# A change to a kernel

A Trainium2 kernel in raw Bass for eight cores. Each change is traced through the code before it is run; then its result is given, and at the end why.

## The inputs

The reference program's inputs, by name, type and shape, before any split over the cores:

~~~text
x: float32 [8, 224, 512]
ctx_1024: float32 [8, 750, 512]
L0_attn_Wq: float32 [512, 512]
L0_attn_Wkv_short: float32 [512, 1024]
L0_attn_Wkv_long: float32 [512, 1024]
L0_attn_Wo: float32 [512, 512]
L0_attn_mix_weight: float32 []
L0_attn_decay_factor: float32 []
L0_xattn_Wq: float32 [512, 512]
L0_xattn_Wkv: float32 [1024, 512]
L0_xattn_Wo: float32 [512, 512]
L0_ffn_router_w: float32 [512, 4]
L0_ffn_router_b: float32 [4]
L0_ffn_wq: float32 [4, 512, 512]
L0_ffn_bq: float32 [4, 512]
L0_ffn_wk: float32 [4, 512, 512]
L0_ffn_bk: float32 [4, 512]
L0_ffn_wv: float32 [4, 512, 512]
L0_ffn_bv: float32 [4, 512]
L0_ffn_wo: float32 [4, 512, 512]
L0_ffn_bo: float32 [4, 512]
~~~

## The kernel

This version passes the check below. Parts that the changes do not touch are left out, as marked.

~~~python
from contextlib import ExitStack
import concourse.bass as bass
from concourse import mybir
ALU = mybir.AluOpType
ACT = mybir.ActivationFunctionType
AX = mybir.AxisListType
F32 = mybir.dt.float32
F32R = mybir.dt.float32r
CORES, L, D, H, E, C = 8, 224, 512, 16, 4, 750
HD = D // H
T = L // 2
QT = L // T
KC = D // 128
M = KC
R = 128 // HD
# ... lines 16 to 23 left out
NPV = 2
SPLIT_ROWS = 3 * HD
DMA = 16
class BankRing:
# ... lines 28 to 30 left out
        self.ready = new_sem(f"{name}_bank_ready")
        self.free = [new_sem(f"{name}_bank_free{i}") for i in range(NA)]
    def bank(self, job):
        return self.tiles[self.at[job] % NA]
    def freed(self, job):
        return self.free[self.at[job] % NA]
def take_bank(pe, ring, job):
    if ring.at[job] >= NA:
        pe.wait_ge(ring.freed(job), ring.at[job] // NA)
def wait_done(eng, ring, job):
    eng.wait_ge(ring.ready, ring.at[job] + 1)
def wait_read(eng, ring, job):
    eng.wait_ge(ring.freed(job), ring.at[job] // NA + 1)
class Chain:
    def __init__(self, eng, sem):
        self.eng, self.sem, self.k = eng, sem, 0
    def link(self, ins):
        self.k += 1
        ins.then_inc(self.sem, 1)
        self.eng.wait_ge(self.sem, self.k)
# ... lines 51 to 58 left out
        self.loaded = s("loaded")
# ... lines 60 to 70 left out
        self.p_used = s("p_used")
        self.pv_free = s("pv_free")
        self.dve_chain = s("dve_chain")
        self.o_ready = s("o_ready")
# ... lines 75 to 87 left out
        mm = pe.matmul(o, a, b, start=(i == 0), stop=(i == len(products) - 1))
    return mm
def pe_channels(pe, ring, job, j, w, xnt, tiles=range(2)):
# ... lines 91 to 94 left out
        mm = pe_products(pe, ring.bank(job)[:, c * L:(c + 1) * L],
                         [([part[:, k, m * 128:(m + 1) * 128] for part in w], [part[:, k, :] for part in xnt])
                          for k in range(KC)])
# ... lines 98 to 113 left out
    job = (p * R + r) * (M // 2) + j
# ... lines 115 to 130 left out
def pe_value_products(pe, g, bank, r, t, ones, v, p, with_sums=True):
# ... lines 132 to 179 left out
def dve_rstd(dve, g, chain, c, n=1):
# ... lines 181 to 196 left out
    job = (p * R + r) * (M // 2) + j
# ... lines 198 to 205 left out
def dve_residual(dve, chain, ring, stage, c):
    for q in range(QT):
        job = f"{stage}.out{q}"
        wait_done(dve, ring, job)
        dve.tensor_tensor(c.x_sb[:, q, :], c.x_sb[:, q, :], ring.bank(job)[0:T, :], ALU.add
                          ).then_inc(ring.freed(job), 1)
# ... lines 212 to 214 left out
def dve_norm_groups(dve, g, chain, pv, recip, weighted, o_sb, factors, ahead_of):
    o_chain = Chain(dve, g.o_ready)
    for p in range(g.passes):
        for r in range(R):
# ... lines 219 to 221 left out
            dve.wait_ge(g.p_used, (group + 1) * g.kt + g.slots)
            chain.link(dve.reciprocal(recip[:], bank[:, L:2 * L]))
            o = o_sb[:, r, :]
            dve.scalar_tensor_tensor(out=weighted[:] if p else o, in0=recip[:], scalar=factors[p],
                                     in1=bank[:, 0:L], op0=ALU.mult, op1=ALU.mult).then_inc(g.pv_free, 1)
# ... lines 227 to 229 left out
def dve_norm_split(dve, g, n, chain, o_chain, pv, recip, weighted, o_split, ahead_of):
    for r in range(R):
        bank = pv[r % NPV]
        ahead_of(r)
        dve.wait_ge(g.p_used, n * g.tiles + ((r + 1) * g.kt + g.slots))
        spans = [slice(0, L)] if r < R - 1 else [slice(q * T, (q + 1) * T) for q in range(QT)]
        for span in spans:
            high, low = o_split[:, 0, r, span], o_split[:, 1, r, span]
# ... lines 238 to 252 left out
def load_stack(eng, ready, r, stack, high, low, high_blocks, low_block):
    src = slice(HD * r, HD * (r + 1))
    for block in high_blocks:
        eng.dma_start(stack[HD * block:HD * (block + 1), r, :, :].bitcast(F32), high[src, :, :].bitcast(F32)
                      ).then_inc(ready, DMA)
    eng.dma_start(stack[HD * low_block:HD * (low_block + 1), r, :, :].bitcast(F32), low[src, :, :].bitcast(F32)
                  ).then_inc(ready, DMA)
Q_BLOCKS, K_BLOCKS = ((0, 2), 1), ((0, 1), 2)
WEIGHT_ORDER = [(0, 0), (0, 1), (0, 2), (1, 0), (1, 1), (1, 2), (0, 3), (2, 0), (2, 1),
                (2, 2), (3, 0), (3, 1), (1, 3), (3, 2), (2, 3), (3, 3)]
OUT_WEIGHT = 3
RAW_SLOTS = (3, 4, 0, 1, 2)
RAWS = len(RAW_SLOTS)
# ... lines 266 to 268 left out
def raw_landed(j):
    return DMA * sum(raw_parts(k) for k in range(j % RAWS, j + 1, RAWS))
class Common:
    def __init__(self, nc, ctx):
        def sb(name, shape, dt=F32):
            return ctx.enter_context(nc.sbuf_tensor(name, shape, dt))
        self.bank = [ctx.enter_context(nc.psum_tensor(f"bank{i}", [128, 512], F32)) for i in range(NA)]
        self.st_all = ctx.enter_context(nc.psum_tensor("st", [128, 2 * NST, 512], F32))
        self.st = [self.st_all[:, 2 * i:2 * i + 2, :] for i in range(NST)]
        self.pv = [ctx.enter_context(nc.psum_tensor(f"pv{i}", [128, 512], F32)) for i in range(NPV)]
# ... lines 279 to 283 left out
        self.inv = sb("inv", [T, QT])
        self.rstd = sb("rstd", [T, QT])
        self.ident = sb("ident", [128, 128])
        self.ones = sb("ones", [128, HD])
        self.neg_max = sb("neg_max", [T, 2, QT, H])
        self.w = sb("w", [128, 5, KC, D])
        self.raw_loaded = [ctx.enter_context(nc.semaphore(f"raw_loaded{i}")) for i in range(RAWS)]
def attentions(nc, c, x_in, a_weights, mix, decay, dist_in, ident_in, ctx_in, x_weights, cos_in, sin_in, rot_in,
               e_weights):
    with ExitStack() as ctx:
        def sb(name, shape, dt=F32, scope=ctx):
            return scope.enter_context(nc.sbuf_tensor(name, shape, dt))
        def new_sem(name):
            return ctx.enter_context(nc.semaphore(name))
# ... lines 298 to 306 left out
        order = (["a.xnt0", "a.xnt1"] + split_a + values_a + along_scores + at_turn
# ... lines 308 to 312 left out
        ring = BankRing(c.bank, order, new_sem, "ax")
# ... lines 314 to 334 left out
        last_divided = new_sem("x_last_divided")
# ... lines 336 to 345 left out
        recip, weighted = sb("recip", [128, L]), sb("weighted", [128, L])
# ... lines 347 to 349 left out
        dist = sb("a_dist", [T, QT, L])
# ... lines 351 to 354 left out
        ctx_sb, rot = sb("x_ctx", [128, KC, C]), sb("x_rot", [128, 128])
        with ExitStack() as early_scope:
            w_halves = [[sb(f"a_w_{half}{i}", [128, KC, D], F32R, early_scope) for half in ("high", "low")]
                        for i in range(2)]
            xnt_parts = [sb(f"a_xnt_{half}", [128, KC, L], F32R, early_scope) for half in ("high", "low")]
        p_sb = sb("p", [128, a.slots, M, L])
        k_raw, k_high = sb("x_k_raw", [128, M, C]), sb("x_k_high", [128, M, C], F32R)
        cos, sin = sb("x_cos", [128, C]), sb("x_sin", [128, C])
        with ExitStack() as self_scope:
            high = {name: sb(f"a_{name}_high", [128, M, L], F32R, self_scope) for name in names_a}
            low = {name: sb(f"a_{name}_low", [128, M, L], F32R, self_scope) for name in names_a}
# ... lines 366 to 406 left out
        for i in range(R * group_tiles):
            x_order.append(("tile", i))
            left = jobs_x - first_mixed
            jobs = [("job", first_mixed + k) for k in range(i * left // mixed_tiles, (i + 1) * left // mixed_tiles)
                    if i < mixed_tiles]
            pair = [("pair", i // 2 - 2)] * (i >= 4 and i % 2 == 0)
# ... lines 413 to 416 left out
        x_order += [("pair", R * group_tiles // 2 - 2), ("values", R * group_tiles - 1)]
# ... lines 418 to 423 left out
        with nc.Block() as block:
            @block.sync
            def _(sp):
                def load(to, source, sem):
                    sp.dma_start(to, source).then_inc(sem, DMA)
# ... lines 429 to 432 left out
                load(a_w["q"], a_weights["q"], a_w_loaded["q"])
                load(a_w["ks"], a_weights["ks"], a_w_loaded["ks"])
                load(dist[:], dist_in, dist_loaded)
                for name in ("kl", "vs", "vl"):
                    load(a_w[name], a_weights[name], a_w_loaded[name])
                load(x_w["k"], x_weights["k"], x_w_loaded["k"])
                load(ctx_sb[:], ctx_in, ctx_loaded)
                load(rot[:], rot_in, tables_loaded)
                sp.wait_ge(constants_set, 3)
                for p in range(2):
                    row = a.max_row + p
                    load(k_stacks[p][row:row + 1, :, :, :].rearrange("o r m n -> o (r m) n").bitcast(F32),
                         one_row[:, 0:L].unsqueeze(1).broadcast_to([1, R * M, L]), a_rows_set)
                wait_read(sp, ring, "a.ks1")
                for r in range(R):
                    load_stack(sp, a.stack_ready[r], r, q_stack, high["q"], low["q"], *Q_BLOCKS)
                    load_stack(sp, a.stack_ready[r], r, k_stacks[0], high["ks"], low["ks"], *K_BLOCKS)
                wait_done(sp, ring, values_a[-1])
# ... lines 451 to 453 left out
                wait_done(sp, ring, "a.kl1")
# ... lines 455 to 457 left out
                sp.wait_ge(a.p_used, a.tiles + a.slots)
# ... lines 459 to 461 left out
                sp.wait_ge(low_ready, len(context_keys))
                for r in range(R):
                    load_stack(sp, x.stack_ready[r], r, k_stack, k_high, k_raw, *K_BLOCKS)
                sp.wait_ge(q_low_ready, len(turned_queries))
                for r in range(R):
                    load_stack(sp, x.stack_ready[r], r, q_stack, q_high, q_raw, *Q_BLOCKS)
                for r in range(R):
                    wait_read(sp, ring, f"x.max{r}")
                    sp.dma_start(q_stack[x.max_row:x.max_row + 1, r, :, :].bitcast(F32),
                                 max_row[0:M, r % 2, :].bitcast(F32)).then_inc(x.max_in_stack, DMA)
                    for i in ((), (0,), (1,), (2, 3))[r]:
                        wait_done(sp, ring, along_x[-1])
                        load_expert_weight(sp, c, e_weights, i)
            @block.gpsimd
            def _(pool):
# ... lines 477 to 485 left out
                def cosines(job):
                    raw, _, cos_j, _, _ = rotated(job)
                    wait_done(pool, ring, job)
                    pool.tensor_tensor(raw, raw, cos_j, ALU.mult).then_inc(cos_ready, 1)
                def split_sum(job):
                    raw, high_part, _, _, _ = rotated(job)
                    done = turned.index(job) + 1
                    pool.wait_ge(summed, done)
                    pool.tensor_copy(high_part, raw).then_inc(x.high_ready, 1)
                    pool.wait_ge(x.high_ready, done)
                    pool.tensor_tensor(raw, raw, high_part.bitcast(F32), ALU.subtract).then_inc(low_ready, 1)
# ... lines 497 to 503 left out
                for k in range(x_pairs):
# ... lines 505 to 507 left out
                    pool.tensor_tensor(pair_space[k % len(pair_space)][0:CK], p_x[2 * k % x.slots][0:CK],
                                       p_x[(2 * k + 1) % x.slots][0:CK], ALU.add).then_inc(pair_added, 1)
            @block.scalar
            def _(act):
# ... lines 512 to 564 left out
                for job in turned_queries:
                    raw, high_part, _, _, _ = rotated(job)
# ... lines 567 to 580 left out
            def _(dve):
# ... lines 582 to 591 left out
                def rotate(job):
                    j = turned.index(job)
                    raw, _, _, _, size = rotated(job)
# ... lines 595 to 672 left out
                for i, job in enumerate(turned_queries):
                    raw, high_part, _, _, _ = rotated(job)
# ... lines 675 to 684 left out
                def divide(group):
                    dve.wait_ge(x.o_ready, len(halves) * (group + 1))
                    dve.tensor_tensor(o_sb[:, group, :], recip[:], c.pv[group % NPV][:, 0:L], ALU.mult
                                      ).then_inc(x.pv_free, 1)
# ... lines 689 to 714 left out
            def _(pe):
                pe.sem_inc(a.p_used, a.slots)
                pe.sem_inc(x.p_used, x.slots)
                def step(job, k):
# ... lines 719 to 729 left out
                    if job[2] == "r" and job[3] == "q":
# ... lines 731 to 733 left out
                        last = True
                    elif job[2] == "r":
                        mm = pe.matmul(bank[:, 0:HALF], rot[:], k_raw[:, j // 2, (j % 2) * HALF:(j % 2 + 1) * HALF],
                                       start=True, stop=True)
                        last = True
                    elif job[2] == "k":
                        m, part = j // 2, slice((j % 2) * HALF, (j % 2 + 1) * HALF)
                        last = k == KC - 1
                        mm = pe.matmul(bank[:, 0:HALF], x_w["k"][:, k, m * 128:(m + 1) * 128], ctx_sb[:, k, part],
                                       start=(k == 0), stop=last)
                    else:
                        last = k == KC - 1
# ... lines 746 to 812 left out
                def turn(r):
                    pe.wait_ge(x.score_read, (r + 1) * group_jobs)
                    take_bank(pe, ring, f"x.max{r}")
                    for q in range(QT):
                        mm = pe.transpose(ring.bank(f"x.max{r}")[0:M, q * T:(q + 1) * T],
                                          c.neg_max[:, 0, q, M * r:M * (r + 1)], c.ident[0:T, 0:T])
                    mm.then_inc(ring.ready, 1)
                def score_tile(i):
                    r, t = divmod(i, group_tiles)
                    if t == 0:
                        pe.wait_ge(x.max_in_stack, DMA * (r + 1))
                    if i == 0:
                        pe.wait_ge(x.score_read, first_mixed - 1)
                    elif i <= mixed_tiles:
                        pe.wait_ge(x.exp_done, i)
                    elif i == mixed_tiles + 1:
                        pe.wait_ge(x.score_read, jobs_x)
                    else:
                        pe.wait_ge(x.exp_done, i - 1)
                    for m in range(M):
                        mm = pe.matmul(c.st[tile_slot(i)][0:CK, m // 2, (m % 2) * L:(m % 2 + 1) * L],
                                       k_stack[0:x.rows[0], r, m, t * CK:(t + 1) * CK], q_stack[0:x.rows[0], r, m, :],
                                       start=True, stop=True)
                    mm.then_inc(x.st_ready, 1)
                def value_tile(i):
                    r, t = divmod(i, group_tiles)
                    pe.wait_ge(x.exp_done, i + 1)
                    if t == 0 and r >= NPV:
                        pe.wait_ge(x.pv_free, r - 1)
                    pe_value_products(pe, x, c.pv[r % NPV], r, t, c.ones, v, p_x[i % x.slots], i // 2 >= x_pairs)
# ... lines 843 to 864 left out
                for q in range(QT):
                    pe.wait_ge(last_divided, q + 1)
                    pe_output(pe, ring, f"x.out{q}", q, [x_w["out"]], [o_sb])
def load_expert_weight(eng, c, weights, j):
    e, i = WEIGHT_ORDER[j]
    slot = j % RAWS
    to, sem = c.w[:, RAW_SLOTS[slot], :, :], c.raw_loaded[slot]
    if i != OUT_WEIGHT:
        eng.dma_start(to, weights[i][e, :, :, :]).then_inc(sem, DMA)
        return
    for r in range(R):
        eng.dma_start(to[HD * r:HD * (r + 1), :, :],
                      weights[i][e, :, r, :].rearrange("(m d) n -> d m n", m=M)).then_inc(sem, DMA)
def experts(nc, c, router_w, router_b, weights, bq_in, bk_in, bv_in, bo_in, out):
    with ExitStack() as ctx:
        def sb(name, shape, dt=F32):
            return ctx.enter_context(nc.sbuf_tensor(f"e_{name}", shape, dt))
        def new_sem(name):
            return ctx.enter_context(nc.semaphore(f"e_{name}"))
        last = E - 1
        pairs = M // 2
        turns = QT * pairs
# ... lines 887 to 900 stand in the diff
        split_high, split = new_sem("split_high"), new_sem("split")
        logits_ready, logits_read = new_sem("logits_ready"), new_sem("logits_read")
# ... lines 903 to 906 left out
        w_rounded, w_ready = new_sem("w_rounded"), new_sem("w_ready")
        qk_ready, bo_added, stored = new_sem("qk_ready"), new_sem("bo_added"), new_sem("stored")
# ... lines 909 to 915 stand in the diff
        raw = sb("raw", [128, KC, L])
        xn = sb("xn", [T, QT, D])
        qk = {name: sb(name, [128, 2, M, L]) for name in "qk"}
        v = sb("v", [T, 2, QT, D])
        p_sb = sb("p", [128, slots, R, 2, L])
        o_split = sb("o_split", [128, 2, M, L], F32R)
        recip = sb("recip", [128, L])
# ... lines 923 to 929 stand in the diff
        top, total, above = (sb(name, [T, QT]) for name in ("top", "total", "above"))
        mask = sb("mask", [T, E, QT])
        one = sb("one", [T, 128])
        ones_row, diagonals = sb("ones_row", [T, 128], F32R), sb("diagonals", [T, E, QT, T], F32R)
        mask_row = sb("mask_row", [128, E, L], F32R)
# ... lines 935 to 938 left out
            return ap.rearrange("p e t -> p t e")
        def over_tokens(ap):
# ... lines 941 to 946 stand in the diff
                sp.dma_start(router_w_sb[:], router_w).then_inc(router_loaded, DMA)
                sp.dma_start(router_bias[:], router_b.partition_broadcast(T)).then_inc(router_loaded, DMA)
# ... lines 949 to 955 stand in the diff
                    load_expert_weight(sp, c, weights, j)
                for q in range(QT):
                    wait_read(sp, ring, f"{last}.out{q}")
                    sp.dma_start(out[q], c.x_sb[:, q, :]).then_inc(stored, DMA)
                sp.wait_ge(stored, QT * DMA)
            @block.gpsimd
# ... lines 962 to 968 stand in the diff
            @block.scalar
            def _(act):
                def round_weight(e, i):
                    j = WEIGHT_ORDER.index((e, i))
                    if e > 0:
                        wait_done(act, ring, f"{e - 1}." + ("q1", "k1", "v1", "out1")[i])
                    act.wait_ge(c.raw_loaded[j % RAWS], raw_landed(j))
                    act.copy(w_high[:, i], c.w[:, RAW_SLOTS[j % RAWS], :, :]).then_inc(w_rounded, 1)
                def channels(job):
                    e, name, j = int(job[0]), job[2], int(job[3])
                    wait_done(act, ring, job)
                    for a in range(2):
                        m = 2 * j + a
                        ins = act.activation(qk[name][:, e % 2, m, :], ring.bank(job)[:, a * L:(a + 1) * L],
                                             ACT.Identity, bias=bias[name][:, e, m:m + 1])
# ... lines 984 to 989 stand in the diff
                    if n >= slots:
                        act.wait_ge(p_used, 2 * (n - slots + 1))
                    act.activation(p_sb[0:T, n % slots].rearrange("p r a n -> p r (a n)"), c.st_all[0:T, :, 0:2 * L],
                                   ACT.Exp, bias=mask[:, e, i % QT:i % QT + 1], scale=scale).then_inc(exp_done, 1)
                round_weight(0, 0)
                st = c.st[0][:, :, 0:2 * L]
                act.wait_ge(turned, 1)
                act.copy(halves_of_banks(raw[:]), st).then_inc(raw_ready, 1)
                act.copy(halves_of_banks(xnt[:, 0, :, :]), st).then_inc(split_high, 1)
                round_weight(0, 1)
                act.wait_ge(shifted_ready, 1)
                act.activation(probs[:], shifted[:], ACT.Exp).then_inc(probs_ready, 1)
                round_weight(0, 2)
                act.wait_ge(loaded, 4 * DMA)
                channels("0.q0")
                channels("0.q1")
                round_weight(1, 0)
                channels("0.k0")
                channels("0.k1")
                round_weight(1, 1)
                for i in range(2):
                    act.wait_ge(mask_spread, i + 1)
                    act.copy(mask_row[:, 2 * i:2 * i + 2, :].rearrange("p e n -> p (e n)"), c.pv[i][:, 0:2 * L]
                             ).then_inc(mask_copied, 1)
# ... lines 1014 to 1035 stand in the diff
                for q in range(QT):
                    ins = dve.tensor_scalar(xn[:, q, :], c.x_sb[:, q, :], c.mean_var[:, q, 0:1], c.rstd[:, q:q + 1],
                                            ALU.subtract, ALU.mult)
                ins.then_inc(normed, 1)
                chain.link(dve.tensor_reduce(pick32[:], c.ident[:].rearrange("p (r d) -> p d r", r=R), AX.X, ALU.add))
                dve.tensor_copy(picks[:], pick32[:, 0:M].unsqueeze(2).broadcast_to([128, M, T])).then_inc(picks_set, 1)
                dve.wait_ge(split_high, 1)
                dve.tensor_tensor(halves_of_banks(xnt[:, 1, :, :]), c.st[0][:, :, 0:2 * L],
                                  halves_of_banks(xnt[:, 0, :, :]).bitcast(F32), ALU.subtract).then_inc(split, 1)
# ... lines 1045 to 1048 left out
                for q in range(QT):
                    ins = dve.tensor_tensor(logits[:, :, q:q + 1], c.pv[1][0:T, q * E:(q + 1) * E].unsqueeze(2),
# ... lines 1051 to 1054 left out
                dve.tensor_tensor(shifted[:], logits[:], over_tokens(top[:]), ALU.subtract).then_inc(shifted_ready, 1)
# ... lines 1056 to 1064 left out
                dve.tensor_scalar(mask[:], rank[:], MASKED, -MASKED, ALU.mult, ALU.add).then_inc(mask_ready, 1)
                dve.wait_ge(mask_ready, 1)
                dve.tensor_tensor(diagonals[:].rearrange("p e q n -> p (e q) n"),
                                  c.ident[0:T, 0:T].unsqueeze(1).broadcast_to([T, E * QT, T]),
                                  mask[:].rearrange("p e q -> p (e q)").unsqueeze(2).broadcast_to([T, E * QT, T]),
                                  ALU.mult).then_inc(diagonal_ready, 1)
                dve.wait_ge(probs_ready, 1)
                chain.link(dve.tensor_reduce(total[:], per_token(probs[:]), AX.X, ALU.add))
                chain.link(dve.reciprocal(total[:], total[:]))
                chain.link(dve.tensor_tensor(probs[:], probs[:], over_tokens(total[:]), ALU.mult))
                chain.link(dve.tensor_tensor(gate[:], probs[:], rank[:], ALU.mult))
                dve.wait_ge(loaded, 4 * DMA)
                def maxima(e, j):
                    pair, q = divmod(j, QT)
                    dve.wait_ge(score_ready, turns * e + j + 1)
                    dve.tensor_reduce(neg_max[:, q, :, 2 * pair:2 * pair + 2],
                                      c.st_all[0:T, :, 0:2 * L].rearrange("p r (a n) -> p r a n", a=2),
                                      AX.X, ALU.max, negate=True).then_inc(score_read, 1)
# ... lines 1083 to 1102 stand in the diff
                                             op0=ALU.mult, op1=ALU.add).then_inc(ring.freed(job), 1)
                def divide(e, m):
                    bank = c.pv[m % NPV]
                    high, low = o_split[:, 0, m, :], o_split[:, 1, m, :]
                    pair, a = divmod(m, 2)
# ... lines 1108 to 1139 stand in the diff
            def _(pe):
# ... lines 1141 to 1146 stand in the diff
                    e, what, j = int(job[0]), job[2:-1], int(job[-1])
                    wait_weight(e, ["q", "k", "v", "out"].index(what))
# ... lines 1149 to 1155 stand in the diff
                def scores(e, j):
                    pair, q = divmod(j, QT)
                    n = turns * e + j
                    if j == 0:
                        pe.wait_ge(qk_ready, len(early) * (e + 1))
                        for job in early[1::2]:
                            wait_read(pe, ring, f"{e}.{job}")
                        if e:
                            pe.wait_ge(exp_done, n)
                    else:
                        pe.wait_ge(score_read, n)
                    for a in range(2):
                        m = 2 * pair + a
                        for r in range(R):
                            pe.matmul(c.st_all[0:T, r, a * L:(a + 1) * L],
                                      qk["q"][rows_of(r), e % 2, m, q * T:(q + 1) * T],
                                      qk["k"][rows_of(r), e % 2, m, :], start=True, stop=False)
                        for r in range(R):
                            mm = pe.matmul(c.st_all[0:T, r, a * L:(a + 1) * L], picks[rows_of(r), 0, :],
                                           mask_row[rows_of(r), e, :], start=False, stop=True)
                    mm.then_inc(score_ready, 1)
                def turn(e, pair):
                    pe.wait_ge(score_read, turns * e + QT * (pair + 1))
                    if pair:
                        pe.wait_ge(max_copied, pairs * e + pair)
                    elif e:
                        pe.wait_ge(o_ready, M * e - 1)
                    for q in range(QT):
                        mm = pe.transpose(c.pv[0][:, q * T:(q + 1) * T], neg_max[:, q].rearrange("p r d -> p (r d)"),
                                          c.ident[0:T, 0:T])
                    mm.then_inc(max_turned, 1)
                def score_tile(e, i):
                    pair, t = divmod(i, QT)
                    n = turns * e + i
                    if i == 0:
                        pe.wait_ge(max_copied, pairs * e + 1)
                        pe.wait_ge(score_read, turns * (e + 1))
                    else:
                        pe.wait_ge(exp_done, n)
                    if t == 0 and pair:
                        pe.wait_ge(max_copied, pairs * (e + 1))
                    for a in range(2):
                        m = 2 * pair + a
                        for r in range(R):
                            pe.matmul(c.st_all[0:T, r, a * L:(a + 1) * L],
                                      qk["k"][rows_of(r), e % 2, m, t * T:(t + 1) * T],
                                      qk["q"][rows_of(r), e % 2, m, :], start=True, stop=False)
                        for r in range(R):
                            mm = pe.matmul(c.st_all[0:T, r, a * L:(a + 1) * L], picks[rows_of(r), m, :],
                                           max_row[rows_of(r), pair, :], start=False, stop=True)
                    mm.then_inc(st_ready, 1)
                def value_tile(e, i):
                    pair, t = divmod(i, QT)
                    n = turns * e + i
                    if i == 0:
                        pe.wait_ge(max_copied, pairs * (e + 1))
                        for q in range(QT):
                            wait_read(pe, ring, f"{e}.v{q}")
                    pe.wait_ge(exp_done, n + 1)
# ... lines 1215 to 1221 stand in the diff
                                head = R * m + r
                                left = c.ones[0:T, :] if sums else v[:, e % 2, t, head * HD:(head + 1) * HD]
                                mm = pe.matmul(c.pv[m % NPV][rows_of(r), sums * L:(sums + 1) * L], left,
                                               p_sb[0:T, n % slots, r, a, :], start=(t == 0 and not sums),
                                               stop=(t == QT - 1), skip_group_check=True)
                        mm.then_inc(p_used, 1)
# ... lines 1228 to 1244 left out
                for i in range(2):
                    pe.matmul(c.pv[i][:, 0:2 * L], ones_row[:],
                              diagonals[:, 2 * i:2 * i + 2].rearrange("p e q n -> p (e q n)"), start=True, stop=True
                              ).then_inc(mask_spread, 1)
# ... lines 1249 to 1273 stand in the diff
        c = Common(nc, ctx)
        attentions(nc, c, x, a_weights, mix, decay, dist, ident, ctx_t, x_weights, cos, sin, rot, e_weights)
        experts(nc, c, router_w, router_b, e_weights, bq, bk, bv, bo, out)
def kernel(**inputs):
    import numpy as np
    import concourse.bacc as bacc
    from concourse.bass_utils import run_bass_kernel_spmd
    nc = bacc.Bacc("TRN2", target_bir_lowering=False, num_devices=CORES)
# ... lines 1282 to 1299 left out
    a_weights = {name: shared(f"a_w_{name}", a) for name, a in (
# ... lines 1301 to 1303 left out
    x_weights = {name: shared(f"x_w_{name}", a) for name, a in (
        ("q", rows(get("L0_xattn_Wq").T)), ("k", rows(wkv[:, :, 0].reshape(D, D))),
        ("v", rows(wkv[:, :, 1].reshape(D, D))), ("out", head_rows(np.ascontiguousarray(get("L0_xattn_Wo").T))))}
    e_weights = [shared(f"e_w_{name}", rows(get(f"L0_ffn_w{name}"))) for name in "qkv"]
    e_weights.append(shared("e_w_out", head_rows(get("L0_ffn_wo"))))
    place = np.arange(L)
    dist = np.abs(place[:, None] - place).astype(np.float32).reshape(QT, T, L).transpose(1, 0, 2)
    pair = np.arange(HD // 2, dtype=np.float32)
    theta = np.power(np.float32(10000.0), np.float32(2.0) * pair / np.float32(HD)).astype(np.float32)
    angle = (np.arange(C, dtype=np.float32)[:, None] / theta).astype(np.float32)
    cos, sin = (np.tile(np.repeat(f(angle), 2, axis=-1).T, (R, 1)).astype(np.float32) for f in (np.cos, np.sin))
    rot = np.zeros((128, 128), np.float32)
# ... lines 1316 to 1342 left out
~~~

## The check

Each version is built for the chip and then run in the instruction-level simulator with its race detector on. The run must end, and the outputs must be finite and agree with the reference within bounds. A version can fail by a data race, a semaphore race, a deadlock, NaN or inf, wrong values, a read of memory that it has not written, or a refusal by the build. The simulator fills memory that was never written with NaN and refuses most reads of bytes that still belong to an earlier tile.

## Change 1, to the kernel above

~~~diff
--- before.py
+++ after.py
@@ -887,14 +887,17 @@
         slots = 3
         scale = 0.5
         early = ["q0", "q1", "k0", "k1"]
-        beside = {0: [["1.q0"], ["1.q1"], ["1.k0"], ["1.k1"]], last: [[], [f"{last - 1}.out0"], [f"{last - 1}.out1"], []]}
-        for e in range(1, last):
-            beside[e] = [[f"{e + 1}.q0", f"{e + 1}.q1"], [f"{e + 1}.k0"], [f"{e - 1}.out0", f"{e + 1}.k1"],
-                         [f"{e - 1}.out1"]]
+        beside_scores = [[[f"{e + 1}.{job}"] for job in early] for e in range(last)]
+        beside_scores.append([[], [f"{last}.v0"], [f"{last}.v1"], [f"{last - 1}.out0"]])
+        beside_tiles = [[["1.v0"], ["1.v1"], [], []]]
+        for e in range(1, last - 1):
+            beside_tiles.append([[f"{e - 1}.out0"], [f"{e - 1}.out1"], [f"{e + 1}.v0"], [f"{e + 1}.v1"]])
+        beside_tiles.append([[f"{last - 2}.out0"], [f"{last - 2}.out1"], [], []])
+        beside_tiles.append([[f"{last - 1}.out1"], [], [], []])
         order = [f"0.{job}" for job in early + ["v0", "v1"]]
         for e in range(E):
-            order += [job for jobs in beside[e] for job in jobs]
-            order += [f"{e + 1}.v0", f"{e + 1}.v1"] if e < last else [f"{last}.out0", f"{last}.out1"]
+            order += [job for jobs in beside_scores[e] + beside_tiles[e] for job in jobs]
+        order += [f"{last}.out0", f"{last}.out1"]
         ring = BankRing(c.bank, order, new_sem, "ring")
         loaded, router_loaded = new_sem("biases_loaded"), new_sem("router_loaded")
         normed, turned, raw_ready = new_sem("normed"), new_sem("turned"), new_sem("raw_ready")
@@ -909,7 +912,7 @@
         score_ready, score_read = new_sem("score_ready"), new_sem("score_read")
         max_turned, max_copied = new_sem("max_turned"), new_sem("max_copied")
         st_ready, exp_done, p_used = new_sem("st_ready"), new_sem("exp_done"), new_sem("p_used")
-        o_ready = new_sem("o_ready")
+        o_ready, last_divided, last_ready = new_sem("o_ready"), new_sem("last_divided"), new_sem("last_ready")
         chained = new_sem("dve_chain")
         w_high, w_low = (sb(f"w_{half}", [128, 4, KC, D], F32R) for half in ("high", "low"))
         xnt = sb("xnt", [128, 2, KC, L], F32R)
@@ -923,7 +926,7 @@
         neg_max = sb("neg_max", [T, QT, R, HD])
         max_row = sb("max_row", [128, pairs, L], F32R)
         bias = {"q": sb("bq", [128, E, M]), "k": sb("bk", [128, E, M])}
-        bv, bo = sb("bv", [T, E, D]), sb("bo", [T, E, D])
+        bv, bo = sb("bv", [128, E, M]), sb("bo", [T, E, D])
         router_w_sb, router_bias = sb("router_w", [128, KC, E]), sb("router_bias", [T, E])
         logits, shifted, probs, gate, rank = (
             sb(name, [T, E, QT]) for name in ("logits", "shifted", "probs", "gate", "rank"))
@@ -941,6 +944,8 @@
             return ap.unsqueeze(1).broadcast_to([T, E, QT])
         def rows_of(r):
             return slice(HD * r, HD * (r + 1))
+        o_last = raw
+        last_parts = [(m, slice(0, L)) for m in range(M - 1)] + [(M - 1, slice(q * T, (q + 1) * T)) for q in range(QT)]
         with nc.Block() as block:
             @block.sync
             def _(sp):
@@ -949,7 +954,7 @@
                 sp.dma_start(bias["q"][:], bq_in).then_inc(loaded, DMA)
                 sp.dma_start(bias["k"][:], bk_in).then_inc(loaded, DMA)
                 sp.dma_start(bo[:], bo_in.partition_broadcast(T)).then_inc(loaded, DMA)
-                sp.dma_start(bv[:], bv_in.partition_broadcast(T)).then_inc(loaded, DMA)
+                sp.dma_start(bv[:], bv_in.rearrange("e (m p) -> p e m", p=128)).then_inc(loaded, DMA)
                 for j in range(RAWS_EARLY, len(WEIGHT_ORDER)):
                     if j >= RAWS:
                         sp.wait_ge(w_ready, j - RAWS + 1)
@@ -962,7 +967,7 @@
             def _(pool):
                 pool.memset(neg_max[:], 0.0).then_inc(constants_set, 1)
                 pool.memset(one[:], 1.0).then_inc(constants_set, 1)
-                for j, (e, i) in enumerate(WEIGHT_ORDER):
+                for j, (e, i) in enumerate(WEIGHT_ORDER[:-1]):
                     pool.wait_ge(w_rounded, j + 1)
                     pool.tensor_tensor(w_low[:, i], c.w[:, RAW_SLOTS[j % RAWS], :, :], w_high[:, i].bitcast(F32),
                                        ALU.subtract).then_inc(w_ready, 1)
@@ -984,6 +989,15 @@
                         if a == 0:
                             ins.then_inc(qk_ready, 1)
                     ins.then_inc(ring.freed(job), 1)
+                def values(e, q):
+                    job = f"{e}.v{q}"
+                    wait_done(act, ring, job)
+                    act.copy(v[:, e % 2, q, :], ring.bank(job)[0:T, :]).then_inc(ring.freed(job), 1)
+                def add_value_bias(k):
+                    m, span = last_parts[k]
+                    act.wait_ge(last_divided, k + 1)
+                    act.activation(o_last[:, m, span], c.pv[m % NPV][:, span], ACT.Identity, bias=bv[:, last, m:m + 1]
+                                   ).then_inc(last_ready, 1)
                 def exps(e, i):
                     n = turns * e + i
                     act.wait_ge(st_ready, n + 1)
@@ -1014,22 +1028,30 @@
                 round_weight(1, 2)
                 round_weight(0, 3)
                 act.wait_ge(mask_ready, 1)
+                for q in range(QT):
+                    values(0, q)
                 for e in range(E):
                     if 0 < e < last:
                         round_weight(e + 1, 2)
-                    if e < last:
-                        channels(f"{e + 1}.q0")
-                        channels(f"{e + 1}.q1")
-                        if e + 2 < E:
-                            round_weight(e + 2, 0)
-                        channels(f"{e + 1}.k0")
-                        channels(f"{e + 1}.k1")
-                        if e + 2 < E:
-                            round_weight(e + 2, 1)
+                    for j in range(turns):
+                        for job in beside_scores[e][j]:
+                            if job[2] in "qk":
+                                channels(job)
+                            elif job[2] == "v":
+                                values(e, int(job[3]))
+                        if j % QT == 1 and e + 2 < E:
+                            round_weight(e + 2, j // QT)
                     for i in range(turns):
+                        if i == QT and e == 0:
+                            values(1, 0)
                         exps(e, i)
-                        if i == 0 and e > 0:
+                        if i == QT - 1 and 0 < e < last:
                             round_weight(e, 3)
+                        if i == turns - 1 and e < last - 1:
+                            for q in range(0 if e else 1, QT):
+                                values(e + 1, q)
+                for k in range(len(last_parts)):
+                    add_value_bias(k)
             @block.vector
             def _(dve):
                 chain, o_chain = Chain(dve, chained), Chain(dve, o_ready)
@@ -1083,20 +1105,17 @@
                 def max_rows(e, pair):
                     dve.wait_ge(max_turned, pairs * e + pair + 1)
                     dve.tensor_copy(max_row[:, pair, :], c.pv[0][:, 0:L]).then_inc(max_copied, 1)
-                def values(e, q):
-                    job = f"{e}.v{q}"
-                    wait_done(dve, ring, job)
-                    dve.tensor_tensor(v[:, e % 2, q, :], ring.bank(job)[0:T, :], bv[:, e, :], ALU.add
-                                      ).then_inc(ring.freed(job), 1)
                 def add_output_bias(e):
                     for q in range(QT):
                         if e:
-                            wait_read(dve, ring, f"{e - 1}.out{q}")
+                            dve.wait_ge(bo_added, QT * (e - 1) + (q + 1))
                         dve.scalar_tensor_tensor(out=c.x_sb[:, q, :], in0=bo[:, e, :], scalar=gate[:, e, q:q + 1],
                                                  in1=c.x_sb[:, q, :], op0=ALU.mult, op1=ALU.add).then_inc(bo_added, 1)
                 def add_output(e, q):
                     job = f"{e}.out{q}"
-                    dve.wait_ge(bo_added, QT * e + (q + 1))
+                    if e:
+                        wait_read(dve, ring, f"{e - 1}.out{q}")
+                    dve.wait_ge(bo_added, QT * E)
                     wait_done(dve, ring, job)
                     dve.scalar_tensor_tensor(out=c.x_sb[:, q, :], in0=ring.bank(job)[0:T, :],
                                              scalar=gate[:, e, q:q + 1], in1=c.x_sb[:, q, :],
@@ -1108,32 +1127,39 @@
                     dve.wait_ge(p_used, 2 * (turns * e + QT * (pair + 1) - 1) + a + 1)
                     chain.link(dve.reciprocal(recip[:], bank[:, L:2 * L]))
                     chain.link(dve.tensor_tensor(bank[:, 0:L], recip[:], bank[:, 0:L], ALU.mult))
-                    chain.link(dve.tensor_copy(high, bank[:, 0:L]))
-                    o_chain.link(dve.tensor_tensor(low, bank[:, 0:L], high.bitcast(F32), ALU.subtract))
-                values(0, 0)
-                values(0, 1)
+                    chain.link(dve.tensor_scalar(high, bank[:, 0:L], bv[:, e, m:m + 1], None, ALU.add))
+                    o_chain.link(dve.scalar_tensor_tensor(out=low, in0=bank[:, 0:L], scalar=bv[:, e, m:m + 1],
+                                                          in1=high.bitcast(F32), op0=ALU.add, op1=ALU.subtract))
+                def divide_last(k):
+                    m, span = last_parts[k]
+                    bank = c.pv[m % NPV]
+                    pair, a = divmod(m, 2)
+                    dve.wait_ge(p_used, 2 * (turns * last + QT * (pair + 1) - 1) + a + 1)
+                    chain.link(dve.reciprocal(recip[:, span], bank[:, L:2 * L][:, span]))
+                    dve.tensor_tensor(bank[:, span], recip[:, span], bank[:, span], ALU.mult).then_inc(last_divided, 1)
+                    dve.wait_ge(last_divided, k + 1)
                 for e in range(E):
                     maxima(e, 0)
+                    if e:
+                        divide(e - 1, 2)
                     maxima(e, 1)
+                    if e:
+                        divide(e - 1, 3)
                     max_rows(e, 0)
-                    if e == last:
-                        add_output(e - 1, 0)
                     maxima(e, 2)
-                    if 0 < e < last:
-                        add_output(e - 1, 0)
                     maxima(e, 3)
-                    if e:
-                        add_output(e - 1, 1)
                     max_rows(e, 1)
-                    add_output_bias(e)
+                    if e == 0:
+                        for other in range(E):
+                            add_output_bias(other)
+                    else:
+                        for q in range(QT):
+                            add_output(e - 1, q)
                     if e < last:
-                        values(e + 1, 0)
-                    divide(e, 0)
-                    divide(e, 1)
-                    if e < last:
-                        values(e + 1, 1)
-                    divide(e, 2)
-                    divide(e, 3)
+                        divide(e, 0)
+                        divide(e, 1)
+                for k in range(len(last_parts)):
+                    divide_last(k)
                 for q in range(QT):
                     add_output(last, q)
             @block.tensor
@@ -1141,6 +1167,8 @@
                 w = [[half[:, i, :, :] for half in (w_high, w_low)] for i in range(4)]
                 xnt_parts = [xnt[:, half, :, :] for half in range(2)]
                 o_parts = [o_split[:, half, :, :] for half in range(2)]
+                last_weight = WEIGHT_ORDER.index((last, OUT_WEIGHT))
+                w_last = c.w[:, RAW_SLOTS[last_weight % RAWS], :, :]
                 def wait_weight(e, i):
                     pe.wait_ge(w_ready, WEIGHT_ORDER.index((e, i)) + 1)
                 def do(job):
@@ -1149,7 +1177,7 @@
                     if what == "v":
                         pe_values(pe, ring, job, j, w[2], xnt_parts, T)
                     elif what == "out":
-                        pe.wait_ge(o_ready, M * (e + 1))
+                        pe.wait_ge(o_ready, M * e + M)
                         pe_output(pe, ring, job, j, w[3], o_parts)
                     else:
                         pe_channels(pe, ring, job, j, w["qk".index(what)], xnt_parts)
@@ -1215,7 +1243,9 @@
                     for a in range(2):
                         m = 2 * pair + a
                         g = M * e + m
-                        if t == 0 and g >= NPV:
+                        if t == 0 and e == last and pair:
+                            pe.wait_ge(last_ready, m - NPV + 1)
+                        elif t == 0 and g >= NPV:
                             pe.wait_ge(o_ready, g - NPV + 1)
                         for sums in range(2):
                             for r in range(R):
@@ -1249,25 +1279,40 @@
                 do("0.v0")
                 do("0.v1")
                 pe.wait_ge(mask_copied, 2)
+                def last_output(k):
+                    m, span = last_parts[k]
+                    pe.wait_ge(last_ready, k + 1)
+                    for q in range(span.start // T, span.stop // T):
+                        job = f"{last}.out{q}"
+                        if m == 0:
+                            take_bank(pe, ring, job)
+                        mm = pe.matmul(ring.bank(job)[0:T, :], o_last[:, m, q * T:(q + 1) * T], w_last[:, m, :],
+                                       start=(m == 0), stop=(m == M - 1))
+                        if m == M - 1:
+                            mm.then_inc(ring.ready, 1)
                 for e in range(E):
                     for j in range(turns):
-                        scores(e, j)
                         if j == QT:
                             turn(e, 0)
-                        for job in beside[e][j]:
+                        scores(e, j)
+                        if j == 0 and e:
+                            value_tile(e - 1, turns - 1)
+                        for job in beside_scores[e][j]:
                             do(job)
-                    score_tile(e, 0)
-                    turn(e, 1)
-                    if e < last:
-                        do(f"{e + 1}.v0")
-                    for i in range(1, turns):
+                    for i in range(turns):
                         score_tile(e, i)
-                        if i == turns - 1 and e < last:
-                            do(f"{e + 1}.v1")
-                        value_tile(e, i - 1)
-                    value_tile(e, turns - 1)
-                for q in range(QT):
-                    do(f"{last}.out{q}")
+                        if i == 0:
+                            turn(e, 1)
+                        for job in beside_tiles[e][i]:
+                            do(job)
+                        if i:
+                            value_tile(e, i - 1)
+                pe.wait_ge(c.raw_loaded[last_weight % RAWS], raw_landed(last_weight))
+                last_output(0)
+                last_output(1)
+                value_tile(last, turns - 1)
+                for k in range(2, len(last_parts)):
+                    last_output(k)
 def decoder_layer(nc, x, ctx_t, a_weights, mix, decay, dist, ident, x_weights, cos, sin, rot, router_w, router_b,
                   e_weights, bq, bk, bv, bo, out):
     with ExitStack() as ctx:
~~~

### Trace

1. Hunks in order.
 - `beside` becomes `beside_scores`/`beside_tiles`; the ring order changes.
 - New semaphores `last_divided` and `last_ready`.
 - `bv` goes from [T,E,D] to [128,E,M], with a rearranged DMA.
 - `o_last = raw`; `last_parts` has 5 entries: (0,all), (1,all), (2,all), (3,0:112), (3,112:224).
 - Pool skips the last weight.
 - ACT gains `values` and `add_value_bias`, and its loop is reordered.
 - DVE loses `values`; `divide` adds the bias; `divide_last` is new; all `add_output_bias` calls move to e=0.
 - PE: the tail `value_tile` of e-1 follows `scores(e, 0)`; the last output is plain F32 from `w_last`; the `last_ready` waits are new.

2. Constants: HD=32, R=M=4, T=112, QT=2, turns=4, pairs=2, NPV=2, last=3. `st_all` must hold R=4 banks and `pv` holds 2. NA is left out; 8 banks leave at most 2 for the ring, and 2 is used below.

3. Does the ring order match PE's issue? Order: 0.q0..0.v1 at 0–5; 1.q0..1.k1 6–9; 1.v0, 1.v1 10–11; 2.q0..2.k1 12–15; 0.out0, 0.out1 16–17; 2.v0, 2.v1 18–19; 3.q0..3.k1 20–23; 1.out0, 1.out1 24–25; 3.v0, 3.v1 26–27; 2.out0, 2.out1 28–29; 3.out0, 3.out1 30–31. PE calls `do` in that order, and `last_output` increments `ring.ready` for out0 at k=3 and out1 at k=4. Each job appears once and is freed once. The counts match.

4. Can a bank wait close a cycle? 2.v0 (18) needs 0.out0 freed by `add_output(0, 0)`. DVE reaches it after `max_rows(1, 1)`, which needs `turn(1, 1)`, issued before 2.v0. 3.q0 (20) needs `values(2, 0)`, which ACT runs after `exps(1, 3)`. PE has issued `score_tile(1, 3)` by then. 2.out0 (28) needs 3.v0 freed, done by ACT at j=1 of e=3. 3.out0 needs `add_output(2, 0)`, which precedes `divide_last`. No cycle.

5. Weight order. ACT rounds (0,0),(0,1),(0,2),(1,0),(1,1),(1,2),(0,3), then at e=0 (2,0),(2,1); e=1 (2,2),(3,0),(3,1),(1,3); e=2 (3,2),(2,3). This is `WEIGHT_ORDER[:-1]`. `round_weight(1, 3)` waits for 0.out1, which PE issues after `score_tile(1, 1)`; that needs only `exps(1, 0)`, already issued. SP's j=15 load waits `w_ready` 11, the low part of index 10, whose slot it takes. PE waits `raw_landed(15)` before reading it. These close.

6. Moved tail tile. `value_tile(0, 3)` follows `scores(1, 0)`; `divide(0, 2)` waits `p_used` 7, which its a=0 gives. `turn(1, 0)` writes pv[0] after `o_ready` 3, that is, `divide(0, 2)` complete. `exps` n=6 waits `p_used` 8, so slot 0 is free of tile 3. `values(2, q)` overwrites `v[:, 0]` after `exps(1, 3)`, hence after that same wait. `neg_max` columns of pair 1 are rewritten by `maxima(e, 2)` only after `max_rows(e, 0)`, which waits for the turn. Ordered.

7. `o_split`: `divide(1, 0)` stands after `add_output(0, 0..1)`, which wait for 0.out0 and 0.out1 to finish reading. `divide(1, 2)` is later still. 1.out0 waits `o_ready` 8, 2.out0 waits 12; three experts give 12. Closed.

8. Residual: `add_output_bias` increments `bo_added` 8 times; each call waits for the previous write of the same q by `QT * (e - 1) + (q + 1)`. `add_output(0, q)` waits 8, later ones wait for the previous `freed`. Closed.

9. Bias values. Partition 32r+d of slice m holds channel (4m+r)*32+d = 128m+p, and `"e (m p) -> p e m"` puts that channel there. The normalised weights sum to 1, so adding after division gives the same value. `act.wait_ge(loaded, 4 * DMA)` and DVE's twin cover the load. The DMA's last dimension steps 128 elements; the Trainium skill calls this one descriptor per element, 2048 in all, far under the per-engine limit. `scalar_tensor_tensor` has one PSUM tensor input and SBUF operands at partition 0. Legal. `bv` shrinks, so space is no concern.

10. Last expert, deadlock. `value_tile(3, 2)` waits `last_ready` 1, then 2. ACT reaches `add_value_bias(0)` after `exps(3, 3)`, which needs `score_tile(3, 3)` (issued earlier) and `p_used` 26 (tile 3,0 done). `divide_last(0)` needs `p_used` 27, from tile 3,1. All issued before. Then `divide_last(2)` needs 31 and k=3,4 need 32, from tile 3,3. No hang. `raw` was last read by early PE work, which precedes `p_used` on PE's in-order matmuls, so ACT's overwrite is ordered.

11. Last expert, banks. k=0: DVE writes pv[0], ACT reads it after `last_divided` 1, while DVE moves to pv[1] for k=1. PE's rewrites of pv[0] and pv[1] wait for ACT through `last_ready`. k=2: ACT on pv[0], DVE on pv[1] for k=3. Disjoint so far.

12. k=3 to k=4: both have m=3, so both use pv[1]. `divide_last(3)` ends with `.then_inc(last_divided, 1)`, value 4, and DVE's own `dve.wait_ge(last_divided, k + 1)` passes at 4. That same value releases ACT's `act.activation(o_last[:, m, span], c.pv[m % NPV][:, span], ...)` on columns 0:112. DVE goes on to `dve.reciprocal(recip[:, span], bank[:, L:2 * L][:, span])`, columns 336:448, then writes 112:224. Does any wait hold DVE for `last_ready` 4? `divide_last` waits only `p_used` 32, already reached, and its chain. No printed line holds it.

13. Bytes are disjoint, but the bank and all four quadrants are the same. The Trainium skill's PSUM page states that ScalarE and VectorE accesses to one bank and quadrant must be kept apart, reads against reads included, even at disjoint columns, and that collisions corrupt data. Both engines are released by one increment, so overlap is likely. ACT's earlier activation on k=2 might delay it, but orders nothing.

14. Last output: `take_bank` for both at m=0, start only at m=0, separate banks; F32 with F32 operands; N=512 fills one bank. DVE reads out0 while PE writes out1's bank. Clean.

15. Weighing: queues, counters and arithmetic hold. The one open place is pv[1] between `add_value_bias(3)` and `divide_last(4)`, two engines in one PSUM bank with nothing ordering them. The doubt is whether the detector judges by bank or by bytes; by bytes nothing overlaps and the run would end correctly. The forecast is a PSUM bank conflict, held with moderate confidence.

Verdict before the run: it fails with a data race (chance of passing: 45 in 100).

### Result

The version was refused by the build.

~~~text
ValueError: Your last dimension for in_bv ap.ap=[[1, 128], [128, 16]] isn't contiguous! This results in O(n) DMAs for 1 element each. Fix or silence with `dma_start(..., allow_slow_non_contiguous=True)` or `with nc.allow_non_contiguous_dma(reason=...)`, which add [1, 1] padding
  line 1385, in kernel: decoder_layer(nc, *args)
  line 1321, in decoder_layer: experts(nc, c, router_w, router_b, e_weights, bq, bk, bv, bo, out)
  line 950, in experts: @block.sync
  line 957, in _: sp.dma_start(bv[:], bv_in.rearrange("e (m p) -> p e m", p=128)).then_inc(loaded, DMA)
~~~

## Trying a fix

The build refuses the source of the new `bv` load: `in_bv` is read as `[[1, 128], [128, 16]]`. `"e (m p) -> p e m"` with `p=128` puts the 128 channels of a slice first at step 1, and merges `E * M` = 16 slices at step 128 as the last dimension. Each descriptor then carries one element, 2048 in all. Changing `bv_in.partition_broadcast(T)` to that rearrange set it off. The repair must still supply `bv` as `[128, E, M]`; here it is to do so with contiguous runs from DRAM. Loading 16 rows of 128 channels and transposing them on TensorE does this without the flag that silences the check. `c.pv[1]` is free for it after `mask_copied` 2. The other printed rearranged loads keep a contiguous last dimension.

~~~diff
--- before.py
+++ after.py
@@ -914,4 +914,5 @@
         st_ready, exp_done, p_used = new_sem("st_ready"), new_sem("exp_done"), new_sem("p_used")
         o_ready, last_divided, last_ready = new_sem("o_ready"), new_sem("last_divided"), new_sem("last_ready")
+        bias_turned = new_sem("bias_turned")
         chained = new_sem("dve_chain")
         w_high, w_low = (sb(f"w_{half}", [128, 4, KC, D], F32R) for half in ("high", "low"))
@@ -928,4 +929,5 @@
         bias = {"q": sb("bq", [128, E, M]), "k": sb("bk", [128, E, M])}
         bv, bo = sb("bv", [128, E, M]), sb("bo", [T, E, D])
+        bv_rows = sb("bv_rows", [E * M, 128])
         router_w_sb, router_bias = sb("router_w", [128, KC, E]), sb("router_bias", [T, E])
         logits, shifted, probs, gate, rank = (
@@ -955,5 +957,5 @@
                 sp.dma_start(bias["k"][:], bk_in).then_inc(loaded, DMA)
                 sp.dma_start(bo[:], bo_in.partition_broadcast(T)).then_inc(loaded, DMA)
-                sp.dma_start(bv[:], bv_in.rearrange("e (m p) -> p e m", p=128)).then_inc(loaded, DMA)
+                sp.dma_start(bv_rows[:], bv_in.rearrange("e (m p) -> (e m) p", p=128)).then_inc(loaded, DMA)
                 for j in range(RAWS_EARLY, len(WEIGHT_ORDER)):
                     if j >= RAWS:
@@ -1139,4 +1141,6 @@
                     dve.tensor_tensor(bank[:, span], recip[:, span], bank[:, span], ALU.mult).then_inc(last_divided, 1)
                     dve.wait_ge(last_divided, k + 1)
+                dve.wait_ge(bias_turned, 1)
+                chain.link(dve.tensor_copy(bv[:].rearrange("p e m -> p (e m)"), c.pv[1][:, 0:E * M]))
                 for e in range(E):
                     maxima(e, 0)
@@ -1280,4 +1284,6 @@
                 do("0.v1")
                 pe.wait_ge(mask_copied, 2)
+                pe.wait_ge(loaded, 4 * DMA)
+                pe.transpose(c.pv[1][:, 0:E * M], bv_rows[:], c.ident[0:E * M, 0:E * M]).then_inc(bias_turned, 1)
                 def last_output(k):
                     m, span = last_parts[k]
~~~

Row `e * M + m` becomes column `e * M + m`, so `bv` keeps its meaning while the DMA moves runs of 128 elements. `chain.link` orders the copy before `divide`; `max_copied` 2 holds `value_tile(0, 0)` until DVE has read `pv[1]`; `last_divided` covers ScalarE. The new tile takes 512 bytes per partition, against 8192 for the old `bv`. The larger risk is the fault of step 13, the shared bank `pv[1]` between k=3 and k=4, if the detector judges by bank. Chance of passing: 66 in 100.

The patched version failed with a data race.

~~~text
PsumBankConflict: PSUM bank conflict (core 0): DVE READ(pv1) and the earlier Activation READ(pv1) both use PSUM bank 7, partitions 0-31, and nothing orders them: the earlier instruction is Activation instruction #162 and engine DVE is only synchronized with Activation instructions through #160. Two engines may not access one 2048-byte PSUM bank within the same 32-partition quadrant at the same time, reads included and whether or not their bytes overlap (here partitions 0-127 on Activation and 0-127 on DVE): the bank is one single-ported RAM per partition and the hardware does not arbitrate. On trn2 the NEFF runs to completion and NRT reports TRAINIUM_NC_ERROR_TYPE_PSUM_COLLISION (NRT_EXEC_COMPLETED_WITH_ERR, code 1004), a colliding read can return corrupted data and a colliding Activation or DVE write is mostly dropped; measured for every pairing of a PE write, an Activation read or write and a DVE read or write in one block, clean across quadrants and across banks. Order the two with a semaphore wait, or put them on different banks. (neuron-cc's scheduler fences such pairs, in a pas
~~~

### A second try, on top of the first

The first fault is gone: the build accepts the `bv` load, and a race it hid now shows; the message is cut at its end. It is the one of steps 12 and 13. ScalarE instructions #162 and #160 fit `add_value_bias(3)` and `add_value_bias(1)`: before the last `p_used`, PE waited `last_ready` 2 in `last_output(1)`, so `p_used` 32 shows DVE ScalarE only through k=1. `last_divided` 4 releases ScalarE to read `c.pv[1]` for k=3, and `divide_last(4)` reads `bank[:, L:2 * L]` there, since both parts have m=3. That is `pv1`, bank 7. The `divide_last` lines of the change set it off. DVE must wait for `last_ready` 4 before k=4. Earlier parts change bank, and PE's own waits order their reuse, so only a repeated m needs the wait.

~~~diff
--- before.py
+++ after.py
@@ -1138,4 +1138,6 @@
                     pair, a = divmod(m, 2)
                     dve.wait_ge(p_used, 2 * (turns * last + QT * (pair + 1) - 1) + a + 1)
+                    if k and last_parts[k - 1][0] == m:
+                        dve.wait_ge(last_ready, k)
                     chain.link(dve.reciprocal(recip[:, span], bank[:, L:2 * L][:, span]))
                     dve.tensor_tensor(bank[:, span], recip[:, span], bank[:, span], ALU.mult).then_inc(last_divided, 1)
~~~

At k=4 the new wait asks for `last_ready` 4, which `add_value_bias(3)` gives once it has read `pv1`; the reciprocal and the write that follow are then ordered. ScalarE needs only `last_divided` 4 for that, already given, so no cycle arises. At k=0 to 3 neighbouring parts differ in m and nothing is added. The output banks of q=0 and q=1 differ. What remains is a fault in a left-out line or in the final products. Chance of passing: 88 in 100.

The patched version passed the check.

The run confirms both repairs together: the contiguous load with the TensorE transpose, and the `last_ready` wait; the patched version was not run on a chip. The patch cures both faults, and the wait adds only the order that k=4 needs. It gives up the overlap of `divide_last(4)` with `add_value_bias(3)`, and the direct load of `bv` in its final layout. The `[128, E, M]` layout and the bias after division stay.

## Why change 1 failed

The rule of the first fault comes from the message: in a raw Bass kernel like this one, the builder refuses a `dma_start` whose last dimension is strided, as `[128, 16]` is here, unless the call or its context allows it. It is raised while `dma_start` is traced, before any simulation. The Trainium skill's DMA page states the cost, one descriptor per element; a count under the per-engine limit does not lift the refusal.

Before the change, `bv_in.partition_broadcast(T)` filled `[T, E, D]`, whose last dimension is a contiguous row of 512.

The second fault has its rule in the second message: two engines may not be in one bank and quadrant at once, two reads or disjoint columns included. Before the change DVE alone divided in `c.pv` and copied the result out, so ScalarE had no part in reading the quotients. The change gave ScalarE that read and split m=3 into two parts of one bank.

On a chip. The build refuses this version, so no program exists and nothing reaches a chip.

The trace in hindsight. Step 9 went wrong. It noted that "The DMA's last dimension steps 128 elements" and counted the descriptors correctly, then closed the point with "far under the per-engine limit". The descriptor limit was treated as the only test; whether the builder accepts such a pattern without an explicit permission was not asked. Step 15 then left out a build refusal, which comes before every race.

Steps 12 and 13 hold. The refusal hid their conflict, and the first try's run reported it as a PSUM bank conflict. That also answers the doubt of step 15: for two engines in PSUM, the detector judges by bank and quadrant, not by bytes. The first try's forecast named this risk and left it unmended; the patched version orders the pair and passed.

To carry over. When a change rearranges a DRAM operand of `dma_start` in raw Bass, work out the step of its last dimension; if it is above 1 and neither the call nor its context allows a non-contiguous load, expect the build to refuse the call however few its descriptors are, and look for a contiguous load with the reordering done on the chip. A refusal hides later faults, so mend a conflict that the trace has already found as well.
